# A change to a kernel

A Trainium2 kernel in raw Bass. Each change is traced through the code before it is run; then its result is given, and at the end why.

## The inputs

The reference program's inputs, by name, type and shape:

~~~text
x: float32 [3327, 256]
adj: float32 [3327, 3327]
L0_gnn_W: float32 [256, 256]
L0_gnn_a: float32 [512, 1]
L0_gnn_wtrans: float32 [512, 256]
L1_gnn_W: float32 [256, 256]
L1_gnn_b: float32 [256]
L2_gnn_weight: float32 [256, 256]
L3_gnn_t: float32 [1]
L3_gnn_weight: float32 [256, 256]
~~~

## The kernel

This version passes the check below. Parts that the changes do not touch are left out, as marked.

~~~python
from contextlib import ExitStack
import numpy as np
import concourse.bass as bass
from concourse import mybir
P = 128
F32 = mybir.dt.float32
F16 = mybir.dt.float16
F8 = mybir.dt.float8e4
U8 = mybir.dt.uint8
I32 = mybir.dt.int32
ALU = mybir.AluOpType
ACT = mybir.ActivationFunctionType
AX = mybir.AxisListType
N, F = 3327, 256
TILES = -(-N // P)
NP = TILES * P
PAIRS = TILES // 2
FB = F // P
HP = 2 * P
CHUNKS = [(0, 7), (7, 13), (13, 20), (20, 26)]
NC = len(CHUNKS)
CM = max(hi - lo for lo, hi in CHUNKS)
# ... lines 23 to 33 left out
def general_program(nc, io, prefix="g_"):
    adj, adj_t, w_att_t, a_vec, wtrans, w1, b1, w2_t, t3, w3, out = (
        io[n] for n in ("adj", "adj_t", "w_att_t", "a_vec", "wtrans", "w1", "b1", "w2_t", "t3", "w3", "out"))
    with ExitStack() as ctx:
        def sb(name, shape, dt=F32):
            return ctx.enter_context(nc.sbuf_tensor(prefix + name, shape, dt))
        def ps(name):
            return ctx.enter_context(nc.psum_tensor(prefix + name, [P, 512], F32))
        def sem(name):
            return ctx.enter_context(nc.semaphore(prefix + name))
# ... lines 44 to 86 left out
        with nc.Block() as block:
            @block.sync
            def _(sp):
                sp.dma_start(xs[:], io["x"]).then_inc(loaded, 16)
                sp.dma_start(ident[:], io["ident"]).then_inc(loaded, 16)
                sp.dma_start(w_att_sb[:], w_att_t.rearrange("(c p) f -> p c f", p=P)).then_inc(loaded, 16)
                sp.dma_start(a_sb[:], a_vec.rearrange("p (s c) -> p s c", s=2)).then_inc(loaded, 16)
                sp.dma_start(wtrans_sb[:], wtrans.rearrange("(c p) f -> p c f", p=P)).then_inc(loaded, 16)
                for layer, w in ((1, w1), (2, w2_t), (3, w3)):
                    sp.dma_start(w_sb[layer][:], w.rearrange("(c p) f -> p c f", p=P)).then_inc(loaded, 16)
# ... lines 97 to 131 left out
        def layer_norm(layer):
# ... lines 133 to 135 left out
            with nc.Block() as block:
                @block.vector
                def _(v):
                    with v.Fori(0, TILES) as t:
                        v.bn_stats(stats[:, bass.ds(t, 1), :], xs[:, bass.ds(t, 1), :]).then_inc(lv, 1)
# ... lines 141 to 167 left out
                    with v.Fori(0, TILES) as t:
                        ht = h[:, bass.ds(t, 1), :]
                        xt = xs[:, bass.ds(t, 1), :]
                        m = mean[:, bass.ds(t, 1)]
                        if layer == 2:
                            v.tensor_scalar(ht, xt, m, None, ALU.is_gt).then_inc(lv, 1)
                        else:
                            v.tensor_scalar(ht, xt, m, 0.0, ALU.subtract, ALU.max).then_inc(lv, 1)
                            v.wait_ge(lv, n + 1 + t * (4 if layer == 0 else 2))
                            v.tensor_scalar(ht, ht, rstd[:, bass.ds(t, 1)], None, ALU.mult).then_inc(lv, 1)
                        if layer == 0:
                            for s, o in enumerate((s_col, t_nodes)):
                                v.wait_ge(lv, n + 2 + s + t * 4)
                                v.scalar_tensor_tensor(ebuf[:, 0:F], h[:, bass.ds(t, 1), :].rearrange("p a f -> p (a f)"),
                                                       1.0, wa[:, s, :], ALU.mult, ALU.mult,
                                                       accum_out=o[:, bass.ds(t, 1)]).then_inc(lv, 1)
# ... lines 184 to 214 left out
        a_here = [sem(f"a_here{p}") for p in range(2)]
# ... lines 216 to 227 left out
        with nc.Block() as block:
            @block.sync
            def _(sp):
                with sp.Fori(0, PAIRS) as k:
                    for p in range(2):
                        t = 2 * k + p
                        sp.wait_ge(a_free[p], k + 1)
                        sp.dma_start(abuf[:, p, :], adj[bass.ds(t * P, P), :]).then_inc(a_here[p], 16)
            @block.vector
            def _(v):
                for p in range(2):
                    v.nop().then_inc(a_free[p], 1)
                with v.Fori(0, PAIRS) as k:
                    for p in range(2):
# ... lines 242 to 247 left out
                        v.wait_ge(a_here[p], 16 * k + 16)
                        v.tensor_reduce(rowsum[:, bass.ds(t, 1)], ab, AX.X, ALU.add).then_inc(vq, 1)
                        step(v.tensor_scalar(ebuf[:], t_row[:], s_col[:, bass.ds(t, 1)], None, ALU.add), 2)
# ... lines 251 to 274 left out
                        xt = xs[:, bass.ds(t, 1), :].rearrange("p a f -> p (a f)")
# ... lines 276 to 329 left out
        def graph_layer(layer):
# ... lines 331 to 338 left out
            with nc.Block() as block:
                @block.sync
                def _(sp):
                    with sp.Fori(0, PAIRS) as k:
                        for p in range(2):
                            sp.wait_ge(y_done[p], k + 1)
                            sp.dma_start(abuf[:, p, :].rearrange("p (j c) -> p j c", j=TILES),
                                         adj_t[bass.ds(k, 1), :, :, p * P:(p + 1) * P].rearrange("a p j c -> p (a j) c"))\
# ... lines 347 to 377 left out
                def _(v):
                    for p in range(2):
                        v.nop().then_inc(y_here[p], 1)
                    with v.Fori(0, PAIRS) as k:
                        for p in range(2):
                            t = 2 * k + p
                            y, z = yp[p][:, 0:F], y_sb[:, p * F:(p + 1) * F]
                            xt = xs[:, bass.ds(t, 1), :].rearrange("p a f -> p (a f)")
                            ht = h[:, bass.ds(t, 1), :].rearrange("p a f -> p (a f)")
                            v.wait_ge(y_done[p], k + 2)
                            if layer == 1:
                                v.tensor_scalar(z, y, dinv[:, bass.ds(t, 1)], None, ALU.mult).then_inc(z_done, 1)
                                v.nop().then_inc(y_here[p], 1)
                            elif layer == 2:
# ... lines 392 to 402 left out
                            elif layer == 2:
# ... lines 404 to 410 left out
        with nc.Block() as block:
            @block.sync
            def _(sp):
                full = (TILES - 1) * P
                sp.dma_start(out[0:full, :].rearrange("(t p) f -> p t f", p=P), xs[:, 0:TILES - 1, :]).then_inc(stored, 16)
                sp.dma_start(out[full:N, :], xs[0:N - full, TILES - 1, :]).then_inc(stored, 16)
                sp.wait_ge(stored, 32)
def fast_program(nc, io, general, prefix="f_"):
    with ExitStack() as ctx:
        def sb(name, shape, dt=F32):
            return ctx.enter_context(nc.sbuf_tensor(prefix + name, shape, dt))
        def sem(name):
            return ctx.enter_context(nc.semaphore(prefix + name))
        UB = 4
        UP_PAIRS = 3
        HW = NP // 2
        CHECKS, CHECKS1 = 2 * TILES, TILES - 1
        xs = sb("xs", [P, TILES, F])
        ident = sb("ident", [P, P])
        ones = sb("ones", [P, P])
        ones16 = sb("ones16", [P, 2], F16)
        a_sb = sb("a_sb", [P, 2, FB])
        wtrans_sb = sb("wtrans_sb", [P, 2 * FB, F])
        t_col = sb("t_col", [P, 1])
        t_scaled = sb("t_scaled", [P, 1])
        omt_scaled = sb("omt_scaled", [P, 1])
        wa16 = sb("wa16", [P, FB, 4], F16)
        wa_sq = sb("wa_sq", [P, FB, 2])
        w0_top = sb("w0_top", [P, 2, 2 * FB])
        w0_far = sb("w0_far", [P, 2 * FB])
        scores = sb("scores", [P, 2, TILES])
        s_col, t_nodes = scores[:, 0, :], scores[:, 1, :]
        dots_low = sb("dots_low", [P, 2, TILES])
        nmr = sb("nmr", [P, TILES])
        x_mat = sb("x_mat", [P, TILES, 4, XW], F16)
        x_flat = x_mat[:].rearrange("p j s c -> p j (s c)")
# ... lines 447 to 459 stand in the diff
        w_sb = {l: s_f32[:, (l - 1) * FB * F:l * FB * F].rearrange("p (c f) -> p c f", c=FB) for l in (1, 2, 3)}
        b_row = s_f32[:, 1536:1792]
        tb = s_f32[:, 1792:2304]
        xo = s_f32[:, 2304:2816].rearrange("p (r f) -> p r f", r=2)
        sign_w = s_flat[:, 5632:6144].rearrange("p (c f) -> p c f", c=FB)
        ident16 = s_flat[:, 6144:6272]
        binary = s_flat[:, 6272:6784].rearrange("p (r f) -> p r f", r=2)
        binary_t = s_flat[:, 6784:7040]
        x2_at = CHUNKS[2][0] * 4 * HP
        x_layer = {1: x_flat[:, :, 0:2 * F], 3: x_flat[:, :, 2 * XW:2 * XW + 2 * F],
                   2: s_flat[:, x2_at:x2_at + TILES * F].rearrange("p (j f) -> p j f", j=TILES)}
        e_rows = sb("e_rows", [TILES, P])
        ext = sb("ext", [P, 2])
        span = sb("span", [P, 1])
        farg = sb("farg", [P, 4, TILES])
        expc = sb("expc", [P, 4, TILES])
        gaps = sb("gaps", [P, 2])
        shift = sb("shift", [P, 2])
        colx = sb("colx", [P, 2, TILES])
        col1 = sb("col1", [P, TILES])
        stats = sb("stats", [P, TILES, 6])
        mean = sb("mean", [P, TILES])
# ... lines 482 to 493 left out
        ubuf = wm[:, 0, 0:UB * F].rearrange("p (r f) -> p r f", r=UB)
        scratch = wm[:, 1, 0:2 * FB * F].rearrange("p (r c f) -> p r c f", r=2, c=FB)
# ... lines 496 to 506 left out
        ya = {(s, p): ps(f"ya{s}{p}") for s in range(2) for p in range(2)}
        yb = {(s, p): ps(f"yb{s}{p}") for s in range(2) for p in range(2)}
        bank_a = [ya[1, 0], ya[1, 1]]
        bank_b = [ya[0, 0], ya[0, 1]]
        bank_c = yb[0, 0]
        ep, op = yb[1, 0], yb[1, 1]
        def turned_part(j, half):
            return x_mat[:, CHUNKS[2][0] + j // 2, 2 * (j % 2) + half, 0:F]
        def z_bank(j):
            return (ya[1, 0], ya[1, 1], yb[0, 0], yb[0, 1])[j] if j < 4 else (ya[1, 0], ya[1, 1], ep, op)[j % 4]
        a8_dram = nc.dram_tensor(prefix + "a8_dram", (PAIRS, P, TILES * HP), U8).ap()
        e_dram = nc.dram_tensor(prefix + "e_dram", (TILES, P), F32).ap()
        adj_t = io["adj_t"]
        always = sem("always")
        waited = sem("waited")
        x_here = [sem(f"x_here{c}") for c in range(4)]
        w_here = sem("w_here")
        late_here = sem("late_here")
        late_w = sem("late_w")
        ln = sem("ln")
        lnv = sem("lnv")
        powd = sem("powd")
        wa_done = sem("wa_done")
        nmr_done = sem("nmr_done")
        cen = sem("cen")
        turned_x = sem("turned_x")
        u_hi = sem("u_hi")
        dot = sem("dot")
        u_lo = sem("u_lo")
        wa16_done = sem("wa16_done")
        dotd = sem("dotd")
        extd = sem("extd")
        expd = sem("expd")
        edone = sem("edone")
        sums_done = sem("sums_done")
        et_done = sem("et_done")
        e_stored = sem("e_stored")
# ... lines 544 to 558 stand in the diff
        s_free = sem("s_free")
        small = sem("small")
        rec_done = sem("rec_done")
        y_done = sem("y_done")
        zs_done = sem("zs_done")
        exr = sem("exr")
        wt16_done = sem("wt16_done")
        flw = sem("flw")
        ex_done = sem("ex_done")
        xc = sem("xc")
        x_done = sem("x_done")
        freed = sem("freed")
        cen1 = sem("cen1")
        x1_hi = sem("x1_hi")
        L = (1, 2, 3)
        pair_here = {(l, r): sem(f"pair_here{l}{r}") for l in L for r in range(2)}
        mm_done = {l: sem(f"mm_done{l}") for l in L}
        tl_done = {l: sem(f"tl_done{l}") for l in L}
        zc = {l: sem(f"zc{l}") for l in L}
        z_done = {l: sem(f"z_done{l}") for l in L}
        zt_psum = {l: sem(f"zt_psum{l}") for l in L}
        zt_done = {l: sem(f"zt_done{l}") for l in L}
        p_done = {l: sem(f"p_done{l}") for l in L}
# ... lines 582 to 588 left out
        bt_done = sem("bt_done")
        xw_psum = sem("xw_psum")
        aggd = sem("aggd")
        nrm = sem("nrm")
        rstdd = sem("rstdd")
        stored = [sem(f"stored{p}") for p in range(2)]
        flagd = sem("flagd")
        flc = sem("flc")
        vp = sem("vp")
        wready = sem("wready")
        vst = sem("vst")
        vs = sem("vs")
        gs = sem("gs")
        XCH = [(0, 6), (6, 14), (14, 20), (20, 26)]
        LN0 = XCH
        LN1 = [(0, TILES - 4), (TILES - 4, TILES - 2), (TILES - 2, TILES)]
        EPILOGUE_AT = {1: (9, 15), 3: (13, 19)}
        Z_FIRST, Z_SECOND = 17, 21
        def in_pairs(eng, pair):
            pair(0, True)
            with eng.Fori(1, PAIRS) as k:
                pair(k, False)
# ... lines 611 to 616 stand in the diff
            lo, hi = CHUNKS[c]
            return s_mat[:, lo:hi, side, :]
        def all_pairs(eng, step):
            step(0, 0, 0)
            step(1, 1, 0)
            with eng.Fori(1, PAIRS // 2) as k:
                for r in range(2):
                    step(2 * k + r, r, k)
            step(PAIRS - 1, 0, PAIRS // 2)
        with nc.Block() as block:
            @block.sync
            def _(sp):
                def wait(signal, value):
                    sp.wait_ge(signal, value)
                    if not isinstance(value, int):
# ... lines 632 to 678 stand in the diff
                def load_check(tile, half, n, first=False):
                    if not first:
                        wait(check_done, n - 1)
                    sp.dma_start(gb[:, half, 0:HW], io["adj"][bass.ds(tile * P, P), half * HW:(half + 1) * HW])\
                      .then_inc(check_here[half], 16)
                def store(t, p, last=False):
                    wait(upd[3], t + 1)
                    even = P - FB * 8 if last else P
                    sp.dma_start(io["out"][bass.ds(t * P, even), :], xo[0:even, p, :]).then_inc(stored[p], 16)
# ... lines 688 to 693 stand in the diff
                        for p in range(2):
                            t = 2 * q + p
                            if p == 0 and layer == 2:
                                continue
                            wait(mm_done[layer], t + 1)
                            if p == 1 and load:
                                load_pair(layer, q + 2, r)
                            if layer == 1:
                                load_check(q, p, t)
                            if layer == 3:
                                load_check(q + 14, p, t + 28)
                                store(t - 2, p)
                    r0 = layer % 2 ^ 1
                    if layer > 1:
                        wait(mm_done[layer - 1], TILES - 2)
                    load_pair(layer, 0, r0)
                    if layer > 1:
                        wait(mm_done[layer - 1], TILES)
                    load_pair(layer, 1, r0 ^ 1)
                    if layer == 1:
                        load_check(0, 0, 0, True)
                        load_check(0, 1, 1, True)
# ... lines 716 to 721 left out
                    wait(mm_done[layer], 2)
# ... lines 723 to 725 left out
                    with sp.Fori(0, (PAIRS - 3) // 2) as k:
                        for i in range(2):
                            pair(2 * k + 1 + i, r0 ^ 1 ^ i)
                    if layer == 1:
                        wait(mm_done[1], TILES - 3)
                        for p in range(2):
                            load_check(PAIRS - 2, p, 2 * PAIRS - 4 + p)
                        wait(mm_done[1], TILES - 1)
                        load_check(PAIRS - 1, 0, CHECKS1 - 1)
                    if layer == 3:
                        pair(PAIRS - 2, r0 ^ 1, False)
                        for t in range(TILES - 4, TILES):
                            store(t, t % 2, t == TILES - 1)
                for p in range(2):
                    wait(stored[p], 16 * PAIRS + 16 * p)
            @block.gpsimd
            def _(g):
                g.memset(minus_half[:], -0.5).then_inc(always, 1)
                g.memset(gaps[:, 0:1], ALPHA - 1.0).then_inc(always, 1)
                g.memset(gaps[:, 1:2], -ALPHA).then_inc(always, 1)
                g.wait_ge(always, 3)
                def inverse_root(lo, hi, which, turn):
                    g.wait_ge(ln, turn)
                    g.tensor_tensor(root[:, which, lo:hi], base[:, which, lo:hi], minus_half[:, which, lo:hi], ALU.pow)\
                     .then_inc(powd, 1)
                for n, (lo, hi) in enumerate(LN0):
                    inverse_root(lo, hi, slice(1, 2), n + 1)
                    g.wait_ge(powd, n + 1)
# ... lines 754 to 767 stand in the diff
                for n, (lo, hi) in enumerate(LN1):
                    inverse_root(lo, hi, slice(0, 2), len(LN0) + n + 1)
                with g.Fori(0, PAIRS) as k:
                    for p in range(2):
                        t = 2 * k + p
                        g.wait_ge(aggd, t + 1)
                        g.sem_inc(waited, 1)
                        g.tensor_scalar(gv[:, p:p + 1], mv[:, p, 1:2], EPS, None, ALU.add).then_inc(gs, 1)
                        g.wait_ge(gs, 2 * t + 1)
                        g.sem_inc(waited, 1)
                        g.tensor_tensor(gv[:, p:p + 1], gv[:, p:p + 1], minus_half[:, 0, 0:1], ALU.pow).then_inc(gs, 1)
                        g.wait_ge(gs, 2 * t + 2)
                        g.sem_inc(waited, 1)
                        g.tensor_scalar(cst[:, p:p + 1], gv[:, p:p + 1], SCALE, None, ALU.mult).then_inc(rstdd, 1)
            @block.scalar
            def _(a):
                def settle():
                    a.sem_inc(waited, 1)
                a.dma_start(w_att_sb, io["w_att_t"].rearrange("(c p) f -> p c f", p=P)).then_inc(w_here, 16)
                a.dma_start(a_sb[:], io["a_vec"].rearrange("p (s c) -> p s c", s=2)).then_inc(w_here, 16)
                a.dma_start(ident[:], io["ident"]).then_inc(w_here, 16)
                a.dma_start(wtrans_sb[:], io["wtrans"].rearrange("(c p) f -> p c f", p=P)).then_inc(late_here, 16)
                a.dma_start(t_col[:], io["t3"].rearrange("(a f) -> a f", a=1).broadcast_to([P, 1])).then_inc(late_here, 16)
                def high_turned(n):
                    a.wait_ge(turned_x, n + 1)
                    a.activation(x_mat[:, CHUNKS[2][0] + n, 0:4:2, 0:F], bank_b[n % 2][:].rearrange("p (b f) -> p b f", b=2),
# ... lines 794 to 816 left out
                a.wait_ge(et_done, 1)
                a.activation(e_rows[:], ep[0:TILES, 0:P], ACT.Copy).then_inc(et_done, 1)
                def x0_high(c):
                    for j in range(*CHUNKS[c]):
# ... lines 821 to 824 left out
                def products(m, r, k, c):
                    lo, hi = CHUNKS[c]
                    n = NC * m + c
                    if c == 0:
                        a.wait_ge(e_here[r], 16 * k + 16)
                    if not isinstance(n, int) or n >= 2:
                        a.wait_ge(lo_done, 2 * n - 2)
                    settle()
                    for j in range(lo, hi):
                        made = a.activation(blocks(gb, c)[:, j - lo, :], e_tile[:, r, :], ACT.Copy, scale=expc[:, 0, j:j + 1])
                    made.then_inc(g_done, 1)
                def highs(m, c):
                    n = NC * m + c
                    a.wait_ge(wm_done, n + 1)
                    if not isinstance(m, int) or m > 0:
                        a.wait_ge(s_free, n - NC + 1)
                    settle()
                    a.activation(weights(c, 2), blocks(wm, c), ACT.Copy, scale=DOWN).then_inc(hm_done, 1)
                    a.wait_ge(wp_done, n + 1)
                    settle()
                    a.activation(weights(c, 0), blocks(gb, c), ACT.Copy, scale=UP).then_inc(hp_done, 1)
                def divide(m, s):
                    a.wait_ge(rec_done, m + 1)
                    if not isinstance(m, int) or m > 0:
                        a.wait_ge(x_done, 2 * m)
                    for p in range(2):
                        a.activation(z0[:, p, :], ya[s, p][:, 0:F], ACT.Copy, scale=rec[:, 2 * p:2 * p + 1]).then_inc(y_done, 1)
# ... lines 852 to 874 left out
                def pair(m, r, k):
                    known = isinstance(m, int)
# ... lines 877 to 879 left out
                    for c in range(NC):
                        if c == NC - 1:
# ... lines 882 to 886 left out
                        if c < NC - 1:
                            products(m, r, k, c + 1)
                        elif not known or m < PAIRS - 1:
# ... lines 890 to 916 left out
                for layer in (1, 3):
                    def product(t, p):
                        a.wait_ge(mm_done[layer], t + 1)
                        scale = dinv[:, bass.ds(t, 1)] if layer == 1 else t_scaled[:]
                        a.activation(tb[:, p * F:(p + 1) * F], bank_a[p][:, F:2 * F], ACT.Copy,
                                     scale=scale).then_inc(tl_done[layer], 1)
                    def sign_product(t):
# ... lines 924 to 927 left out
                        a.activation(x_layer[2][:, bass.ds(t, 1), 0:F], bank_b[1][:, 0:F].rearrange("p (a f) -> p a f", a=1),
# ... lines 929 to 947 left out
            def _(pe):
                def settle():
                    pe.sem_inc(waited, 1)
# ... lines 951 to 979 left out
                def weigh(first, last):
                    for j in range(first, last):
                        if j >= 4:
                            pe.wait_ge(xlo, 2 * (j - 4) + 2)
                        if j == 6:
                            pe.wait_ge(et_done, 2)
# ... lines 986 to 999 left out
                        turn_pair(n + 2)
                pe.wait_ge(wt16_done, 4)
                weigh(0, 4)
                pe.wait_ge(dotd, 6)
                pe.matmul(op[:, 0:2 * P], ones[:], w_res[:, 0:2 * P], start=True, stop=True).then_inc(extd, 1)
                pe.wait_ge(edone, 2)
                pe.transpose(ep[0:TILES, 0:P], expc[:, 3, :], ident[:]).then_inc(et_done, 1)
                def turn(t, p, bank, done, ready, blocks, per=1):
                    pe.wait_ge(ready, per * t + per)
                    for c in range(blocks):
                        tr = pe.transpose(bank[:, c * P:(c + 1) * P], y_sb[:, p, c * P:(c + 1) * P], ident[:])
                    tr.then_inc(done, 1)
                def project(t, bank, w, blocks, turned, done):
                    pe.wait_ge(turned, t + 1)
                    for c in range(blocks):
                        mm = pe.matmul(bank[:, 0:F], yt_sb[:, c * P:(c + 1) * P], w[:, c, :],
                                       start=(c == 0), stop=(c == blocks - 1))
                    mm.then_inc(done, 1)
                def main_block(s, j, c, last):
                    for p in range(2):
                        i = slice(p * P, (p + 1) * P)
                        def add(bank, side, x_side, start=False, stop=False):
# ... lines 1022 to 1028 stand in the diff
                        if last and p == 1:
                            mm.then_inc(freed, 1)
                        add(yb[s, p], 2, 2, start=(j == 0))
                        add(yb[s, p], 3, 2)
                        mm = add(yb[s, p], 2, 3, stop=(j == TILES - 1))
                    if j == CHUNKS[c][1] - 1:
                        mm.then_inc(s_free, 1)
                def pair(m, s, k):
                    known = isinstance(m, int)
                    for c in range(NC):
# ... lines 1039 to 1045 stand in the diff
                            if c == 0:
                                weigh(4, Z_FIRST)
                                pe.wait_ge(vp, 2)
                                pe.wait_ge(sums_done, 2)
                            if c == 1:
                                weigh(Z_FIRST, Z_SECOND)
                            if c == 2:
# ... lines 1053 to 1059 stand in the diff
                all_pairs(pe, pair)
                def layer_epilogue(layer, t, p, part, first=False):
                    if part == 0:
                        turn(t, p, ep, zt_psum[layer], z_done[layer], FB)
                    else:
                        if first:
                            pe.wait_ge(x_done if layer == 1 else read_o[1], TILES)
                            pe.wait_ge(late_w, 64)
                        else:
                            pe.wait_ge(read_o[layer], t)
                        project(t, op, w_sb[layer], FB, zt_done[layer], p_done[layer])
                def sign_turn(t, p):
                    pe.wait_ge(binary_done, t + 1)
                    for c in range(FB):
                        mm = pe.matmul(bank_b[0][:, c * P:(c + 1) * P], binary[:, p, c * P:(c + 1) * P], ident16,
                                       start=True, stop=True)
                    mm.then_inc(bt_psum, 1)
                def sign_multiply(t):
                    pe.wait_ge(bt_done, t + 1)
                    for c in range(FB):
                        mm = pe.matmul(bank_b[1][:, 0:F], binary_t[:, c * P:(c + 1) * P], sign_w[:, c, :],
                                       start=(c == 0), stop=(c == FB - 1))
                    mm.then_inc(xw_psum, 1)
                for layer in L:
                    W = F if layer == 2 else 2 * F
                    r0 = layer % 2 ^ 1
                    def block(j, p, r):
                        at = j * HP + p * P
                        return pe.matmul(bank_a[p][:, 0:W], a8_pair[:, r, at:at + P], x_layer[layer][:, j, 0:W],
# ... lines 1089 to 1142 left out
            def _(v):
                def settle():
                    v.sem_inc(waited, 1)
                v.memset(ones[:], 1.0).then_inc(vp, 1)
                v.memset(ones16[:], 1.0).then_inc(vp, 1)
# ... lines 1148 to 1164 left out
                def low_turned(n):
                    v.wait_ge(u_hi, n + 1)
                    at = x_mat[:, CHUNKS[2][0] + n, :, 0:F]
# ... lines 1168 to 1206 left out
                step(v.tensor_scalar(w_res[:, P:2 * P], ident[:], ext[:, 1:2], None, ALU.mult))
                v.wait_ge(extd, 1)
                step(v.tensor_reduce(ext[:, 0:1], op[:, 0:P], AX.X, ALU.max))
                step(v.tensor_scalar(shift[:], gaps[:], ext[:, 0:1], None, ALU.mult))
                v.tensor_reduce(ext[:, 1:2], op[:, P:2 * P], AX.X, ALU.min).then_inc(extd, 1)
                v.wait_ge(extd, 2)
                step(v.tensor_tensor(span[:], ext[:, 0:1], ext[:, 1:2], ALU.subtract))
                step(v.tensor_scalar(s_col, s_col, ext[:, 0:1], 0.0, ALU.add, ALU.max))
                v.tensor_scalar(s_col, s_col, span[:], 1.0 - ALPHA, ALU.min, ALU.mult).then_inc(extd, 1)
                v.wait_ge(expd, 2)
                def sums(half):
                    return x_flat.rearrange("p j (g h c) -> p g h j c", g=2, h=2)[:, :, half, :, F]
                v.tensor_scalar(colx[:], expc[:, 1:3, :], S0 / (WT * SCALE), None, ALU.mult).then_inc(expd, 1)
                v.wait_ge(expd, 3)
                def x0_low(c):
                    for j in range(*CHUNKS[c]):
                        for s in range(2):
                            v.wait_ge(xhi, 2 * j + 2)
                            v.scalar_tensor_tensor(x_mat[:, j, 2 * s + 1, 0:F], z_bank(j)[:, s * F:(s + 1) * F],
                                                   colx[:, s, j:j + 1], x_mat[:, j, 2 * s, 0:F],
                                                   ALU.mult, ALU.subtract).then_inc(xlo, 1)
                def score_sums():
# ... lines 1229 to 1244 stand in the diff
                     .then_inc(lo_done, 1)
                    v.wait_ge(wp_done, n + 1)
                    v.wait_ge(hp_done, n + 1)
                    settle()
                    v.scalar_tensor_tensor(weights(c, 1), blocks(gb, c), UP, weights(c, 0), ALU.mult, ALU.subtract)\
                     .then_inc(lo_done, 1)
                def divisors(m, s):
                    v.wait_ge(s_free, NC * m + NC)
                    settle()
                    for p in range(2):
                        for i, bank in enumerate((ya[s, p], yb[s, p])):
                            v.tensor_scalar(den[:, 2 * p + i:2 * p + i + 1], bank[:, F:F + 1], TINY, None, ALU.max)\
                             .then_inc(small, 1)
                        v.tensor_copy(rowsum[:, bass.ds(2 * m + p, 1)], ya[s, p][:, F + 1:F + 2]).then_inc(small, 1)
                    v.wait_ge(small, 6 * m + 6)
                    settle()
                    v.reciprocal(rec[:], den[:]).then_inc(rec_done, 1)
                def whole(t, s, p):
                    v.wait_ge(y_done, t + 1)
                    settle()
                    v.scalar_tensor_tensor(z0[:, p, :], yb[s, p][:, 0:F], rec[:, 2 * p + 1:2 * p + 2], z0[:, p, :],
                                           ALU.mult, ALU.add).then_inc(zs_done, 1)
                def elu(t, p):
                    xt = xs[:, bass.ds(t, 1), :].rearrange("p a f -> p (a f)")
# ... lines 1269 to 1275 left out
                    v.bn_stats(stats[:, bass.ds(t, 1), :], xs[:, bass.ds(t, 1), :]).then_inc(xc, 1)
                ln_step = chain(lnv, 0)
                def row_sizes(run):
                    lo, hi = LN1[run]
                    v.wait_ge(xc, 2 * hi)
                    means(ln_step, lo, hi)
                    ln_step(v.tensor_scalar(base[:, 0, lo:hi], rowsum[:, lo:hi], 1.0, None, ALU.max))
                    ln_step(v.tensor_scalar(has_one[:, lo:hi], rowsum[:, lo:hi], 0.0, 1.0 / SCALE, ALU.is_gt, ALU.mult))
                    variances(ln_step, lo, hi)
                def row_scales(run):
                    lo, hi = LN1[run]
                    v.wait_ge(powd, len(LN0) + run + 1)
                    ln_step(v.tensor_tensor(dinv[:, lo:hi], dinv[:, lo:hi], has_one[:, lo:hi], ALU.mult))
                    v.scalar_tensor_tensor(col1[:, lo:hi], rstd[:, lo:hi], SCALE * SCALE, dinv[:, lo:hi],
                                           ALU.mult, ALU.mult).then_inc(scale_done, 1)
                    v.wait_ge(scale_done, run + 1)
                def low1(lo, hi):
                    for j in range(lo, hi):
                        v.wait_ge(x1_hi, j + 1)
                        v.scalar_tensor_tensor(x_layer[1][:, j, F:2 * F], ubuf[:, j % UB, :],
                                               col1[:, j:j + 1], x_layer[1][:, j, 0:F],
                                               ALU.mult, ALU.subtract).then_inc(x_ready[1], 1)
                def first_pair():
# ... lines 1299 to 1312 stand in the diff
                    if known and m == 0:
                        first_pair()
                        return
# ... lines 1316 to 1322 stand in the diff
                                    whole(2 * m - 4 + p, r, p)
                            if c == 1:
                                for p in range(2):
                                    elu(2 * m - 4 + p, p)
                        if known and m == PAIRS - 1 and c == 1:
                            row_sizes(0)
                all_pairs(v, pair)
                t = TILES - 4
                for p in range(2):
                    whole(t + p, 1, p)
                row_scales(0)
                low1(0, 4)
                for p in range(2):
                    elu(t + p, p)
                row_sizes(1)
                low1(4, 16)
                row_scales(1)
                low1(16, t + 2)
                divisors(PAIRS - 1, 0)
                for p in range(2):
                    whole(t + 2 + p, 0, p)
                v.wait_ge(late_w, 64)
# ... lines 1345 to 1359 left out
                def check(n, half):
                    v.wait_ge(check_here[half], 8 * n + (16 if half == 0 else 8))
                    settle()
                    v.scalar_tensor_tensor(gb[:, half, 0:HW], gb[:, half, 0:HW], 0.0, gb[:, half, 0:HW],
                                           ALU.is_gt, ALU.not_equal, accum_out=bad[:, bass.ds(n, 1)]).then_inc(check_done, 1)
                for layer in L:
                    def product(t, p):
# ... lines 1367 to 1369 left out
                        if layer == 1:
                            v.scalar_tensor_tensor(z, y, dinv[:, bass.ds(t, 1)], tl, ALU.mult, ALU.add)\
                             .then_inc(z_done[1], 1)
                        else:
                            hi = x_layer[3][:, bass.ds(t, 1), 0:F].rearrange("p a f -> p (a f)")
                            lo = x_layer[3][:, bass.ds(t, 1), F:2 * F].rearrange("p a f -> p (a f)")
# ... lines 1376 to 1380 left out
                    def update(t, p, k, first=False):
                        xt = xs[:, bass.ds(t, 1), :].rearrange("p a f -> p (a f)")
                        o = bank_a[p][:, 0:F] if layer == 2 else op[:, 0:F]
                        v.wait_ge(mm_done[2] if layer == 2 else p_done[layer], t + 1)
                        if layer == 1:
# ... lines 1386 to 1390 left out
                            v.bn_stats(stl[:, p, :], xs[:, bass.ds(t, 1), :]).then_inc(upd[1], 1)
# ... lines 1392 to 1395 left out
                            v.tensor_scalar(binary[:, p:p + 1, :], xs[:, bass.ds(t, 1), :], 2.0, gm[:],
                                            ALU.mult, ALU.is_gt).then_inc(binary_done, 1)
                        elif layer == 2:
# ... lines 1399 to 1401 left out
                            v.bn_stats(stl[:, p, :], xs[:, bass.ds(t, 1), :]).then_inc(upd[2], 1)
# ... lines 1403 to 1411 left out
                    def norm(t, p):
                        v.wait_ge(rstdd, t + 1)
                        v.tensor_scalar(ubuf[:, p:p + 1, :], xs[:, bass.ds(t, 1), :], mv[:, p, 0:1], 0.0,
                                        ALU.subtract, ALU.max).then_inc(nrm, 1)
                        v.wait_ge(nrm, 2 * t + 1)
                        v.tensor_scalar(x_layer[3][:, bass.ds(t, 1), 0:F], ubuf[:, p:p + 1, :], cst[:, p:p + 1], None,
                                        ALU.mult).then_inc(nrm, 1)
                        v.wait_ge(nrm, 2 * t + 2)
                        v.scalar_tensor_tensor(x_layer[3][:, bass.ds(t, 1), F:2 * F], ubuf[:, p:p + 1, :], cst[:, p:p + 1],
                                               x_layer[3][:, bass.ds(t, 1), 0:F], ALU.mult, ALU.subtract)\
# ... lines 1422 to 1461 left out
                    elif layer == 2:
# ... lines 1463 to 1483 left out
def kernel(x, adj, L0_gnn_W, L0_gnn_a, L0_gnn_wtrans, L1_gnn_W, L1_gnn_b, L2_gnn_weight, L3_gnn_t, L3_gnn_weight):
# ... lines 1485 to 1488 left out
    arrays = {
        "x": np.ascontiguousarray(x_pad.reshape(TILES, P, F).transpose(1, 0, 2)),
        "adj": adj_pad,
        "adj_t": np.ascontiguousarray(
            adj_pad.reshape(PAIRS, HP, TILES, P).transpose(0, 3, 2, 1)),
# ... lines 1494 to 1504 left out
    io = {n: nc.dram_tensor(n + "_dram", a.shape, mybir.dt.from_np(a.dtype), kind="ExternalInput").ap()
          for n, a in arrays.items()}
    io["out"] = nc.dram_tensor("out_dram", (N, F), F32, kind="ExternalOutput").ap()
# ... lines 1508 to 1510 left out
~~~

## The check

Each version is built for the chip and then run in the instruction-level simulator with its race detector on. The run must end, and the outputs must be finite and agree with the reference within bounds. A version can fail by a data race, a semaphore race, a deadlock, NaN or inf, wrong values, a read of memory that it has not written, or a refusal by the build. The simulator fills memory that was never written with NaN and refuses most reads of bytes that still belong to an earlier tile.

## Change 1, to the kernel above

~~~diff
--- before.py
+++ after.py
@@ -447,13 +447,12 @@
         s_mat = sb("s_mat", [P, TILES, 4, HP], F16)
         s_flat = s_mat[:].rearrange("p j s c -> p (j s c)")
         s_f32 = s_flat.bitcast(F32)
-        a32 = sb("a32", [P, 2, CM * HP])
         gb = sb("gb", [P, 2, CM * HP])
         wm = sb("wm", [P, 2, CM * HP])
-        a8 = sb("a8", [P, TILES, HP], F8)
+        a8 = sb("a8", [P, 2, TILES, HP], F8)
         e_tile = sb("e_tile", [P, 2, HP])
         y_sb = sb("y_sb", [P, 2, 2 * F])
-        a8_pair = a32[:].rearrange("p r c -> p (r c)").bitcast(F8)[:, 0:2 * TILES * HP].rearrange("p (r c) -> p r c", r=2)
+        a8_pair = a8[:].rearrange("p r j c -> p r (j c)")
         w_att_sb = s_f32[:, 0:FB * F].rearrange("p (c f) -> p c f", c=FB)
         u_slots = wm[:, 0, 0:2 * UP_PAIRS * F].rearrange("p (n b f) -> p n b f", n=UP_PAIRS, b=2)
         wt16 = y_sb[:].rearrange("p r c -> p (r c)").bitcast(F16).rearrange("p (h c f) -> p h c f", h=2, c=FB)
@@ -544,15 +543,14 @@
         zd = sem("zd")
         xhi = sem("xhi")
         xlo = sem("xlo")
-        a_here = [sem(f"a_here{i}") for i in range(2)]
         e_here = [sem(f"e_here{i}") for i in range(2)]
-        a8_stored = [sem(f"a8_stored{c}") for c in range(NC)]
+        a8_stored = {(r, c): sem(f"a8_stored{r}{c}") for r in range(2) for c in range(NC)}
         g_done = sem("g_done")
         wm_done = sem("wm_done")
         wp_done = sem("wp_done")
         hm_done = sem("hm_done")
         hp_done = sem("hp_done")
-        a8_here = [sem(f"a8_here{c}") for c in range(NC)]
+        a8_here = {(r, c): sem(f"a8_here{r}{c}") for r in range(2) for c in range(NC)}
         check_here = [sem(f"check_here{i}") for i in range(2)]
         check_done = sem("check_done")
         lo_done = sem("lo_done")
@@ -611,6 +609,9 @@
         def part(buffer, c):
             lo, hi = CHUNKS[c]
             return buffer[:, c % 2, 0:(hi - lo) * HP]
+        def a8_part(r, c):
+            lo, hi = CHUNKS[c]
+            return a8_pair[:, r, lo * HP:hi * HP]
         def blocks(buffer, c):
             return part(buffer, c).rearrange("p (j c) -> p j c", c=HP)
         def weights(c, side):
@@ -632,47 +633,36 @@
                         sp.sem_inc(waited, 1)
                 for c, (j0, j1) in enumerate(XCH):
                     sp.dma_start(xs[:, j0:j1, :], io["x"][:, j0:j1, :]).then_inc(x_here[c], 16)
-                def load_chunk(m, c):
-                    lo, hi = CHUNKS[c]
-                    sp.dma_start(blocks(a32, c), adj_t[bass.ds(m, 1), :, lo:hi, :].rearrange("a p j c -> p (a j) c"))\
-                      .then_inc(a_here[c % 2], 16)
                 def load_e(m, r):
                     sp.dma_start(e_tile[:, r, :].rearrange("p (a c) -> p a c", a=2),
                                  e_dram[bass.ds(2 * m, 2), :].rearrange("(o a) c -> o a c", o=1).broadcast_to([P, 2, P]))\
                       .then_inc(e_here[r], 16)
-                def store_a8(m, c):
+                def store_a8(m, r, k, c):
                     lo, hi = CHUNKS[c]
-                    wait(a8_here[c], 16 * (m + 1))
+                    wait(a8_here[r, c], 16 * k + 16)
                     sp.dma_start(a8_dram[bass.ds(m, 1), :, lo * HP:hi * HP].rearrange("a p c -> p (a c)"),
-                                 a8[:, lo:hi, :].rearrange("p j c -> p (j c)").bitcast(U8)).then_inc(a8_stored[c], 16)
+                                 a8[:, r, lo:hi, :].rearrange("p j c -> p (j c)").bitcast(U8)).then_inc(a8_stored[r, c], 16)
                 def pair(m, r, k):
-                    start = isinstance(m, int) and m == 0
+                    if isinstance(m, int) and m == 0:
+                        wait(et_done, 2)
+                        sp.dma_start(e_dram, e_rows[:]).then_inc(e_stored, 16)
+                        wait(e_stored, 16)
+                        load_e(0, 0)
+                        load_e(1, 1)
                     for c in range(NC):
-                        n = NC * m + c
-                        if not (start and c < 2):
-                            wait(wp_done, n - 1)
-                        load_chunk(m, c)
-                        if start and c == 1:
-                            wait(et_done, 2)
-                            sp.dma_start(e_dram, e_rows[:]).then_inc(e_stored, 16)
-                            wait(e_stored, 16)
-                            load_e(0, 0)
-                            load_e(1, 1)
-                        elif not start and c == 1 and not (isinstance(m, int) and m == PAIRS - 1):
+                        if c == 1 and not (isinstance(m, int) and m in (0, PAIRS - 1)):
                             wait(g_done, NC * m)
                             load_e(m + 1, 1 - r)
-                        if not (start and c < 2):
-                            store_a8(m if c >= 2 else m - 1, (c - 2) % NC)
+                        store_a8(m, r, k, c)
                 all_pairs(sp, pair)
-                for c in (2, 3):
-                    store_a8(PAIRS - 1, c)
                 wait(s_free, NC * (PAIRS - 1) + 1)
                 for layer, w in ((1, "w1"), (2, "w2_t"), (3, "w3")):
                     sp.dma_start(w_sb[layer], io[w].rearrange("(c p) f -> p c f", p=P)).then_inc(late_w, 16)
                 sp.dma_start(b_row, io["b1"].rearrange("(a f) -> a f", a=1).broadcast_to([P, F])).then_inc(late_w, 16)
                 wait(wp_done, NC * PAIRS)
                 for c in range(NC):
-                    wait(a8_stored[c], 16 * PAIRS)
+                    wait(a8_stored[0, c], 16 * (PAIRS // 2 + 1))
+                    wait(a8_stored[1, c], 16 * (PAIRS // 2))
                 def load_pair(layer, q, r):
                     sp.dma_start(a8_pair[:, r].bitcast(U8), a8_dram[bass.ds(q, 1), :, :].rearrange("a p c -> p (a c)"))\
                       .then_inc(pair_here[layer, r], 16)
@@ -688,6 +678,7 @@
                     if last:
                         rest = N - t * P
                         sp.dma_start(io["out"][t * P + even:N, :], xo[even:rest, p, :]).then_inc(stored[p], 16)
+                wait(s_free, NC * PAIRS)
                 wait(lo_done, 2 * NC * PAIRS)
                 for layer in L:
                     def pair(q, r, load=True):
@@ -754,14 +745,15 @@
                     g.tensor_tensor(nmr[:, lo:hi], neg_mean[:, lo:hi], rstd[:, lo:hi], ALU.mult).then_inc(nmr_done, 1)
                 def load_a8(m, c):
                     lo, hi = CHUNKS[c]
-                    if not isinstance(m, int) or m > 0:
-                        g.wait_ge(s_free, NC * m + c - NC + 1)
+                    if m > 1:
+                        g.wait_ge(s_free, NC * (m - 2) + c + 1)
                         g.sem_inc(waited, 1)
-                        g.wait_ge(a8_stored[c], 16 * m)
+                        g.wait_ge(wp_done, NC * (m - 2) + c + 1)
                         g.sem_inc(waited, 1)
-                    g.dma_start(a8[:, lo:hi, :], adj_t[m, :, lo:hi, :])\
-                     .then_inc(a8_here[c], 16)
-                g.wait_ge(et_done, 2)
+                        g.wait_ge(a8_stored[m % 2, c], 16 * (m // 2))
+                        g.sem_inc(waited, 1)
+                    g.dma_start(a8[:, m % 2, lo:hi, :], adj_t[m, :, lo:hi, :])\
+                     .then_inc(a8_here[m % 2, c], 16)
                 for m in range(PAIRS):
                     for c in range(NC):
                         load_a8(m, c)
@@ -1022,7 +1014,7 @@
                             return pe.matmul(bank[:, 0:F + 1], s_mat[:, j, side, i], x_mat[:, j, x_side, 0:F + 1],
                                              start=start, stop=stop)
                         add(ya[s, p], 0, 0, start=(j == 0))
-                        pe.matmul(ya[s, p][:, F + 1:F + 2], a8[:, j, i], ones16[:, 0:1], start=False,
+                        pe.matmul(ya[s, p][:, F + 1:F + 2], a8[:, s, j, i], ones16[:, 0:1], start=False,
                                   stop=(j == TILES - 1), skip_group_check=True)
                         add(ya[s, p], 1, 0)
                         mm = add(ya[s, p], 0, 1, stop=(j == TILES - 1))
@@ -1039,7 +1031,7 @@
                         n = NC * m + c
                         if not known or m > 0:
                             pe.wait_ge(lo_done, 2 * n + 2)
-                            pe.wait_ge(a8_here[c], 16 * m + 16)
+                            pe.wait_ge(a8_here[s, c], 16 * k + 16)
                         if c == 0 and (not known or m > 1):
                             pe.wait_ge(zs_done, 2 * m - 2)
                         if known and m == 0:
@@ -1053,7 +1045,7 @@
                                 weigh(Z_SECOND, TILES)
                             pe.wait_ge(xlo, 2 * CHUNKS[c][1])
                             pe.wait_ge(lo_done, 2 * n + 2)
-                            pe.wait_ge(a8_here[c], 16 * m + 16)
+                            pe.wait_ge(a8_here[s, c], 16 * k + 16)
                         settle()
                         for j in range(*CHUNKS[c]):
                             main_block(s, j, c, known and m == PAIRS - 1)
@@ -1229,16 +1221,16 @@
                     v.tensor_scalar(sums(0), expc[:, 1:3, :], S0, None, ALU.mult).then_inc(sums_done, 1)
                     v.wait_ge(sums_done, 1)
                     v.scalar_tensor_tensor(sums(1), expc[:, 1:3, :], S0, sums(0), ALU.mult, ALU.subtract).then_inc(sums_done, 1)
-                def produce(m, c):
+                def produce(m, r, k, c):
                     n = NC * m + c
                     known = isinstance(n, int)
-                    v.wait_ge(a_here[c % 2], 16 * (2 * m + c // 2 + 1))
+                    v.wait_ge(a8_here[r, c], 16 * k + 16)
                     v.wait_ge(g_done, n + 1)
                     if not known or n >= 2:
                         v.wait_ge(lo_done, 2 * n - 2)
                     settle()
-                    v.tensor_tensor(part(wm, c), part(gb, c), part(a32, c), ALU.min).then_inc(wm_done, 1)
-                    v.scalar_tensor_tensor(part(gb, c), part(gb, c), 1.0, part(a32, c), ALU.max, ALU.mult).then_inc(wp_done, 1)
+                    v.tensor_tensor(part(wm, c), part(gb, c), a8_part(r, c), ALU.min).then_inc(wm_done, 1)
+                    v.scalar_tensor_tensor(part(gb, c), part(gb, c), 1.0, a8_part(r, c), ALU.max, ALU.mult).then_inc(wp_done, 1)
                     v.wait_ge(hm_done, n + 1)
                     settle()
                     v.scalar_tensor_tensor(weights(c, 3), blocks(wm, c), DOWN, weights(c, 2), ALU.mult, ALU.subtract)\
@@ -1299,14 +1291,14 @@
                     x0_low(0)
                     score_sums()
                     x0_low(1)
-                    produce(0, 0)
-                    produce(0, 1)
+                    produce(0, 0, 0, 0)
+                    produce(0, 0, 0, 1)
                     x0_low(2)
-                    produce(0, 2)
+                    produce(0, 0, 0, 2)
                     v.wait_ge(late_here, 32)
                     step(v.tensor_scalar(t_scaled[:], t_col[:], 1.0 / SCALE, None, ALU.mult))
                     v.tensor_scalar(omt_scaled[:], t_col[:], -1.0 / SCALE, 1.0 / SCALE, ALU.mult, ALU.add).then_inc(wready, 1)
-                    produce(0, 3)
+                    produce(0, 0, 0, 3)
                     x0_low(3)
                 def pair(m, r, k):
                     known = isinstance(m, int)
@@ -1316,7 +1308,7 @@
                     for c in range(NC):
                         if c == NC - 1:
                             divisors(m - 1, 1 - r)
-                        produce(m, c)
+                        produce(m, r, k, c)
                         if not known or m > 1:
                             if c == 0:
                                 for p in range(2):
~~~

### Trace

1. Hunks in order.
- Buffers: `a32` goes. `a8` becomes `[P, 2, TILES, HP]` F8. `a8_pair` becomes a view of `a8`.
- Semaphores: `a_here` goes. `a8_stored` and `a8_here` are keyed `(r, c)`, eight each.
- `a8_part(r, c)` is new.
- SP: `load_chunk` goes, `store_a8(m, r, k, c)` runs in its own pair, and the e-row start moves to the head of pair 0. The tail `store_a8` calls go, and the final `a8_stored` waits become 16*7 and 16*6.
- SP before the layers: `wait(s_free, NC * PAIRS)` is added.
- GpSimd: `load_a8` writes slot `m % 2` with new waits, and `g.wait_ge(et_done, 2)` goes.
- PE: reads `a8[:, s, j, i]` and waits `a8_here[s, c]` for `16 * k + 16`, in both branches.
- Vector: `produce(m, r, k, c)` reads `a8_part`, and its callers follow.

2. Space. `a32` was 2*7*256*4 = 14336 bytes per partition. `a8` grows from 26*256 = 6656 to 13312 bytes. The net is 7680 bytes less, so the allocation shrinks. Semaphores change by -2+4+4 = +6. The printed fast-program list is below the 256 on the core, of which some are reserved, though a few declarations are left out.

3. Shapes. `a8[:].rearrange("p r j c -> p r (j c)")` gives [128, 2, 6656]. `a8_part(r, 1)` is columns 1792 to 3328, 1536 wide, and `part(gb, 1)` is 0:(13-7)*256 = 1536. Chunk 0 gives 1792 against 1792. Both are 2-D. `load_pair` bitcasts F8 to U8 at equal size, 6656 columns, which matches `a8_dram` at TILES*HP.

4. Is F8 legal as a Vector input beside F32? The Trainium skill, on Vector scalar operands and streams, says elements are converted to the fp32 datapath, and a bit-exact fp8e4 read is reported for pointer scalars. `ALU.min`, `ALU.max` and `ALU.mult` write F32 outputs `wm` and `gb`. All operands start at partition 0, so the different-quadrant hazard of two SBUF inputs does not arise.

Value question: the old operand was the F32 adjacency, the new one its fp8 cast. For 0 and 1 the cast is exact. The later `check` computes `(a > 0) != a` into `bad`, so this path is meant for a binary matrix, and the layer matmuls already use `a8`. The products are unchanged for 0/1.

5. The casting DMA. `load_a8` is issued from `g`, and the engine for a cast is GpSimd by the skill's DMA page. `adj_t` was loaded uncast into F32 `a32`, so source is F32 and destination F8. The target `a8[:, m % 2, lo:hi, :]` is [P, n, HP], and the source `adj_t[m, :, lo:hi, :]` has that shape.

6. Slot and count mapping. `all_pairs` calls (0,0,0), (1,1,0), then 2k+r for k = 1..5, then (12,0,6). PAIRS // 2 = 6, so `Fori(1, 6)` covers pairs 2..11. Hence m % 2 = r and m // 2 = k.
- Pair 0: loads reach 16, wait 16.
- Pair 7: r=1, k=3, wait 64; slot-1 loads are 1,3,5,7, so 64.
- Pair 12: wait 112; slot-0 loads number seven, so 112.
The final `a8_stored` waits are 112 for slot 0 and 96 for slot 1, with six odd pairs. All agree.

7. Reuse of a slot. For m=2, c=0: `s_free` >= 1, `wp_done` >= 1, `a8_stored[0, 0]` >= 16.
- PE: `s_free` sits on the last matmul of chunk 0, and the skill says matmuls complete in program order, so every `a8` read of that chunk is finished.
- Vector: `wp_done` is on the second reader. The first reader is the `wm` one; `s_free` for the chunk followed `lo_done` 2n+2, which followed `hm_done`, which followed `wm_done`. Both Vector reads are covered.
- SP: the store's full increment covers the DRAM copy.
For m=12, c=3: `s_free` >= 44, `wp_done` >= 44, `a8_stored[0, 3]` >= 96. Pair 10 chunk 3 has n = 43, and slot-0 stores 0..10 are six, 96. Each wait names exactly the previous occupant.

8. Could two DMAs on one semaphore satisfy one wait? Load m+2 is issued only after the store of m, which followed `a8_here[r, c]` in full. Store m+2 follows load m+2, which waited for store m. So each key has at most one DMA in flight, and the partial-increment hazard described on the skill's DMA page is absent.

9. Removed `et_done` wait on `g`. The first loads may now run during setup. Nothing printed uses `a8` before them: `ubuf`, `scratch` and `u_slots` are views of `wm`, `wt16` of `y_sb`, `w_att_sb` of `s_f32`. Lines 482 to 493 and 496 to 506 are left out, so an alias there cannot be excluded but is not shown. The first readers wait `a8_here`.

10. Deadlock over e-rows. SP in pair 0 waits `et_done` 2, stores e, loads both tiles, then stores a8. Setup needs nothing that SP does later, apart from loads already issued. In pair m, `load_e(m + 1, 1 - r)` now follows `store_a8(m, r, k, 0)`, hence load (m,0), hence chunk 0 of pair m-2. For m=3 this needs pair 1 chunk 0, whose e rows were loaded at the start. For m=5 it needs pair 3, whose e rows came in pair 2's turn. The dependency always points back.

The overwritten `e_tile[:, 1 - r]` was read by pair m-1, and `g_done` >= 4m says those products ended. For m=11 the load fetches e for pair 12, and m=12 skips. Pair 1 fetches pair 2, so none is missing.

11. GpSimd's queue. Load (12,3) needs only pair 10. Its LN1 roots come after all loads and are needed by `row_scales(0)`, after `all_pairs` on Vector. No cycle. PE pair m-2 waits `zs_done` for pair m-4, produced in Vector pair m-2 after `produce(m-2, 0)`, which does not need load m.

12. Aliasing in the layer phase. `load_pair(1, 0, 0)` overwrites `a8` slot 0. Before it SP has waited `wp_done` 52, all stores, `s_free` 52 and `lo_done` 104. The final PE reads of pairs 11 and 12 are therefore finished, as are the Vector reads. `s_free` ends at 13*4 = 52, so the wait can be met. Without that wait PE's row-sum matmuls would be exposed; the line `wait(s_free, NC * PAIRS)` covers them. The PE layer readers wait on `pair_here` in lines left out, over an unchanged shape.

13. Removed SP `wp_done` waits protected only `a32`. The late weights still wait `s_free` 49, and `load_check` into `gb` still follows `lo_done` 104.

14. Weighing. No fault is found; the residue is an unseen alias and the mixed F32/F8 Vector operands. The riskiest new access is `load_pair` over `a8`, closed by `wait(s_free, NC * PAIRS)`. The forecast is that the version passes.

Verdict before the run: it passes the check (chance of passing: 85 in 100).

### Result

The version passed the check.

## Why change 1 passed

A near version failed with a semaphore race:

~~~text
SemaphoreRace: SP (I-62) waits for semaphore $141 f_a8_here0 >= 16, which can be met by Pool (I-502) (incremented it to 16) and also by Pool (I-506) (incremented it to 32): on hardware the wait may pass after either.
~~~

From that version to this one (the hunks that bear on the fault; 4 others are left out):

~~~diff
--- before.py
+++ after.py
@@ -545,5 +545,5 @@
         xlo = sem("xlo")
         e_here = [sem(f"e_here{i}") for i in range(2)]
-        a8_stored = [sem(f"a8_stored{c}") for c in range(NC)]
+        a8_stored = {(r, c): sem(f"a8_stored{r}{c}") for r in range(2) for c in range(NC)}
         g_done = sem("g_done")
         wm_done = sem("wm_done")
@@ -551,5 +551,5 @@
         hm_done = sem("hm_done")
         hp_done = sem("hp_done")
-        a8_here = [sem(f"a8_here{c}") for c in range(NC)]
+        a8_here = {(r, c): sem(f"a8_here{r}{c}") for r in range(2) for c in range(NC)}
         check_here = [sem(f"check_here{i}") for i in range(2)]
         check_done = sem("check_done")
@@ -638,9 +638,9 @@
                                  e_dram[bass.ds(2 * m, 2), :].rearrange("(o a) c -> o a c", o=1).broadcast_to([P, 2, P]))\
                       .then_inc(e_here[r], 16)
-                def store_a8(m, r, c):
+                def store_a8(m, r, k, c):
                     lo, hi = CHUNKS[c]
-                    wait(a8_here[c], 16 * (m + 1))
+                    wait(a8_here[r, c], 16 * k + 16)
                     sp.dma_start(a8_dram[bass.ds(m, 1), :, lo * HP:hi * HP].rearrange("a p c -> p (a c)"),
-                                 a8[:, r, lo:hi, :].rearrange("p j c -> p (j c)").bitcast(U8)).then_inc(a8_stored[c], 16)
+                                 a8[:, r, lo:hi, :].rearrange("p j c -> p (j c)").bitcast(U8)).then_inc(a8_stored[r, c], 16)
                 def pair(m, r, k):
                     if isinstance(m, int) and m == 0:
@@ -750,8 +751,8 @@
                         g.wait_ge(wp_done, NC * (m - 2) + c + 1)
                         g.sem_inc(waited, 1)
-                        g.wait_ge(a8_stored[c], 16 * (m - 1))
+                        g.wait_ge(a8_stored[m % 2, c], 16 * (m // 2))
                         g.sem_inc(waited, 1)
                     g.dma_start(a8[:, m % 2, lo:hi, :], adj_t[m, :, lo:hi, :])\
-                     .then_inc(a8_here[c], 16)
+                     .then_inc(a8_here[m % 2, c], 16)
                 for m in range(PAIRS):
                     for c in range(NC):
@@ -1031,5 +1032,5 @@
                         if not known or m > 0:
                             pe.wait_ge(lo_done, 2 * n + 2)
-                            pe.wait_ge(a8_here[c], 16 * m + 16)
+                            pe.wait_ge(a8_here[s, c], 16 * k + 16)
                         if c == 0 and (not known or m > 1):
                             pe.wait_ge(zs_done, 2 * m - 2)
@@ -1045,5 +1046,5 @@
                             pe.wait_ge(xlo, 2 * CHUNKS[c][1])
                             pe.wait_ge(lo_done, 2 * n + 2)
-                            pe.wait_ge(a8_here[c], 16 * m + 16)
+                            pe.wait_ge(a8_here[s, c], 16 * k + 16)
                         settle()
                         for j in range(*CHUNKS[c]):
@@ -1221,8 +1222,8 @@
                     v.wait_ge(sums_done, 1)
                     v.scalar_tensor_tensor(sums(1), expc[:, 1:3, :], S0, sums(0), ALU.mult, ALU.subtract).then_inc(sums_done, 1)
-                def produce(m, r, c):
+                def produce(m, r, k, c):
                     n = NC * m + c
                     known = isinstance(n, int)
-                    v.wait_ge(a8_here[c], 16 * m + 16)
+                    v.wait_ge(a8_here[r, c], 16 * k + 16)
                     v.wait_ge(g_done, n + 1)
                     if not known or n >= 2:
~~~

The easiest place to break is the two-slot load. `load_a8` waits only `if m > 1`, so pairs 0 and 1 of one chunk can be in flight together.

The near version counted both on `a8_here[c]`. Its message says SP's wait for `f_a8_here0 >= 16` can be met by Pool (I-502) and also by Pool (I-506). These are likely the chunk 0 loads of pairs 0 and 1, and the wait likely that of `store_a8` for pair 0. The message gives the rule. The DMA page of the Trainium skill gives the reason: a DMA's 16 increments come from engines that finish independently, so two DMAs on one semaphore can fill a count before either has landed.

Here `.then_inc(a8_here[m % 2, c], 16)` separates the slots. The next load on a key, m + 2, waits for `a8_stored[m % 2, c]`, which follows SP's wait. It also waits for `s_free` and `wp_done`, which follow the PE's and Vector's waits. So no later load can meet a wait for an earlier one. `a8_stored[r, c]` is safe likewise: the store of pair m follows the load of m, which waited for the store of m - 2. The near version also shared `a8_stored[c]` between slots; that hazard was not the one reported.

On a chip. No chip run of this version is shown, and a pass in the simulator leaves that open.

The trace in hindsight. Step 8 decided it: it asked whether two DMAs on one semaphore could satisfy one wait and found "each key has at most one DMA in flight". It argued through the store alone, and that is enough for the PE's and Vector's own waits too: the load of m + 2 comes after the full count of the load of m, so its increments are ordered after those the waits counted. `s_free` and `wp_done` in step 7 also order it after the waits themselves. The counts of step 6 recount: seven even pairs give 112, six odd pairs 96.

The pass settles, for the simulator, the mixed F32 and F8 Vector operands of step 4. It also shows no fault from the unseen aliases of step 9 or from the layer readers of step 12, which rested on left-out lines.

To carry over. When one buffer becomes two slots whose DMAs may be in flight together, check that each slot has its own completion semaphore. Check also, where a wait counts only the previous DMA on it, that the next one is issued only after the previous one's full count has arrived, or after every wait for the previous one has passed.
